# A change to a kernel

A Trainium2 kernel in raw Bass. Each change is traced through the code before it is run; then its result is given, and at the end why.

## The reference

~~~python
import numpy as np
import jax
import jax.numpy as jnp
def _softmax(x, axis=-1):
    return jax.nn.softmax(x, axis=axis)
def _gelu(x):
    return jax.nn.gelu(x, approximate=True)
def _silu(x):
    return jax.nn.silu(x)
def _sigmoid(x):
    return jax.nn.sigmoid(x)
def _layernorm(x, axis=-1, eps=1e-05):
    m = jnp.mean(x, axis=axis, keepdims=True)
    v = jnp.var(x, axis=axis, keepdims=True)
    return (x - m) / jnp.sqrt(v + eps)
def _scatter_add(tgt, idx, src, axis=0):
    return tgt.at[idx].add(src)
def _segment_sum(src, seg, n):
    return jax.ops.segment_sum(src, seg, n)
kernel_name = 'mk_adj_preln_d1_adj_r2_e38114'
def setup_inputs(seed: int=0):
    np.random.seed(seed)
    _w = jnp.asarray
    def _rec_inputs():
        import jax
        import jax.numpy as jnp
        _gk = jax.random.key(seed)
        x = -0.000929 + 1 * jax.random.normal(jax.random.fold_in(_gk, 1), (8192, 128), jnp.float32)
        _w = (1.0 + jnp.arange(8192, dtype=jnp.float32)) ** (-0.5)
        _w = _w / _w.mean()
        _pij = jnp.clip(0.00195312 * _w[:, None] * _w[None, :], 0.0, 1.0)
        _a = jax.random.uniform(jax.random.fold_in(_gk, 2), (8192, 8192)) < _pij
        _a = jnp.logical_or(_a, jnp.eye(8192, dtype=bool))
        _af = _a.astype(jnp.float32)
        _af = _af * jax.random.uniform(jax.random.fold_in(_gk, 3), (8192, 8192), jnp.float32, 0.05, 1)
        adj = _af
        return (x, adj)
    x, adj = _rec_inputs()
    def _L0_gnn_setup():
        import jax, jax.numpy as jnp
        import numpy as np
        N, E, D = (4096, 4096, 128)
        key = jax.random.key(seed)
        k1, k2 = jax.random.split(key)
        X = jax.random.normal(k1, (N, D), dtype=jnp.float32)
        H = jax.random.uniform(k2, (N, E), dtype=jnp.float32)
        return {'X': X, 'H': H}
    _L0_gnn_all = _L0_gnn_setup()
    _L0_gnn_in = {k: v for k, v in _L0_gnn_all.items() if k in ()}
    del _L0_gnn_all
    return {'x': x, 'adj': adj}
def reference(x, adj):
    import jax
    import jax.numpy as jnp
    def _L0_gnn_ref(X, H):
        import jax, jax.numpy as jnp
        import numpy as np
        N, E, D = (4096, 4096, 128)
        msg = jnp.matmul(H.T, X)
        inv_deg = 1.0 / H.sum(axis=0)
        inv_deg = jnp.where(jnp.isinf(inv_deg), 0.0, inv_deg)
        return msg * inv_deg[:, None]
    h = jnp.maximum(_layernorm(x, axis=-1), 0.0)
    x = x + _L0_gnn_ref(h, adj)
    return x
_drawn_inputs = setup_inputs
def setup_inputs(seed=0):
    import zlib
    import numpy as np
    out = dict(_drawn_inputs(seed))
    spreads = {}
    factors = {}
    for name, (base, spread) in spreads.items():
        noise = np.random.default_rng([zlib.crc32(name.encode()), seed]).standard_normal(out[name].shape)
        drawn = base * np.exp(spread * noise) if base else spread * noise
        out[name] = jnp.asarray(drawn.astype(out[name].dtype))
    for name, factor in factors.items():
        out[name] = (out[name] * factor).astype(out[name].dtype)
    return out
~~~

## The kernel

This version passes the check below. Parts that the changes do not touch are left out, as marked.

~~~python
from contextlib import ExitStack
import numpy as np
import concourse.bass as bass
from concourse import mybir
ALU = mybir.AluOpType
ACT = mybir.ActivationFunctionType
F32 = mybir.dt.float32
F32R = mybir.dt.float32r
P = 128
EPS = 1e-5
FLT_MAX = float(np.finfo(np.float32).max)
BANKS = 8
BANK = 512
RAW = 6
RING = 3
SPLIT_BANK0 = 0
WHOLE_BANK0 = 3
DEGREE_BANK0 = 5
TURN_BANK = 7
def build_gnn_kernel(nc: bass.Bass, x: bass.AP, adj: bass.AP, out: bass.AP):
    N, D = x.shape
    TILES = N // P
    GROUP_COLS = 2048
    GROUPS = N // GROUP_COLS
    BLOCKS = GROUP_COLS // P
    SPLIT = (11, 12, 12, 12)
    WHOLE = tuple(BLOCKS - s for s in SPLIT)
    SUM_W = D + 1
    WHOLE_BANKS = 2
    PER_BANK = tuple((-(-w // 2), w // 2) for w in WHOLE)
    PER_ROUND = BANK // P
    ROUNDS = 3
    POOL_BLOCKS = (3, 4, 4, 4)
    MAX_COLS = max(SPLIT) * P
    HEAD = TILES % RAW
    ITERS = TILES // RAW
# ... lines 37 to 41 left out
    def split_cols(g):
        return SPLIT[g] * P
    def pool_cols(g):
        return POOL_BLOCKS[g] * P
    def round_blocks(g, r):
        return range(r * PER_ROUND, min((r + 1) * PER_ROUND, SPLIT[g]))
    def round_cols(g, r):
        return r * BANK, min(BANK, split_cols(g) - r * BANK)
    HALF = HEAD // 2
# ... lines 51 to 56 left out
    with ExitStack() as ctx:
        def sb(name, shape, dt=F32):
            return ctx.enter_context(nc.sbuf_tensor(name, shape, dt))
        def sem(name):
            return ctx.enter_context(nc.semaphore(name))
        adj_raw = sb("adj_raw", [P, RAW, GROUP_COLS])
        adj_hi = sb("adj_hi", [P, RING, MAX_COLS], F32R)
        adj_lo = sb("adj_lo", [P, RING, MAX_COLS], F32R)
# ... lines 65 to 68 left out
        h_fixed = sb("h_fixed", [P, RING, 2, D], F32R)
        deg_pool = sb("deg_pool", [P, 2, max(POOL_BLOCKS) * P])
        deg_dve = sb("deg_dve", [P, 2 * BANK])
        split_sums = sb("split_sums", [P, MAX_COLS])
        whole_sums = sb("whole_sums", [P, WHOLE_BANKS, max(n[0] for n in PER_BANK) * SUM_W])
        identity = sb("identity", [P, P])
# ... lines 75 to 82 left out
        deg_sums = sb("deg_sums", [P, max(SPLIT)])
        deg_seen = sb("deg_seen", [P, PER_ROUND, P])
# ... lines 85 to 88 left out
        sums = ctx.enter_context(nc.psum_tensor("sums", [P, BANKS, BANK], F32))
        adj_landed = [sem(f"adj_landed{k}") for k in range(RAW)]
        x_landed = [sem(f"x_landed{n}") for n in range(len(x_parts) - 1)]
        hi_ready = sem("hi_ready")
        fixed_ready = sem("fixed_ready")
        lo_ready = sem("lo_ready")
        deg_added = sem("deg_added")
        pool_added = sem("pool_added")
        multiplied = sem("multiplied")
        whole_final = sem("whole_final")
        degrees_read = sem("degrees_read")
        degrees_turned = sem("degrees_turned")
        split_final = sem("split_final")
        whole_copied = sem("whole_copied")
        split_copied = sem("split_copied")
        turned = sem("turned")
        round_finished = sem("round_finished")
        half_finished = sem("half_finished")
        whole_finished = sem("whole_finished")
        constants_set = sem("constants_set")
        ones_set = sem("ones_set")
        head_step = sem("head_step")
        head_var_ready = sem("head_var_ready")
        head_rstd_ready = sem("head_rstd_ready")
        head_relu_ready = sem("head_relu_ready")
        head_hi_ready = sem("head_hi_ready")
        head_moments_ready = sem("head_moments_ready")
        head_subtracted = sem("head_subtracted")
# ... lines 117 to 130 left out
        def tile_of(i, k):
            return k if i is None else HEAD + RAW * i + k
        def unit(g, i, k):
            return g * TILES + tile_of(i, k)
        def slot(g, i, k, slots):
            return (g * TILES + (k if i is None else HEAD + k)) % slots
        def uses(g, i, k):
            if i is None:
                return (g * TILES + k) // RAW + 1
            return (g * TILES + HEAD + k) // RAW + i + 1
        def wait_back(eng, semaphore, g, i, k, back):
            if g > 0 or not (i is None or isinstance(i, int)) or tile_of(i, k) >= back:
                eng.wait_ge(semaphore, unit(g, i, k) - back + 1)
        def chunk_tiles(i):
            return (0, HEAD) if i is None else (HEAD + RAW * i, RAW)
        def wait_chunk(eng, semaphore, i):
            eng.wait_ge(semaphore, 1 if i is None else i + 2)
        def wait_scale(eng, semaphore, i):
            eng.wait_ge(semaphore, i + 1)
        def wait_fixed(eng, g, i, k):
            if g == 0 and i is None and k < HALF:
                eng.wait_ge(head_lo_ready, 1)
            else:
                eng.wait_ge(fixed_ready, unit(g, i, k) + 1 - HALF)
        def whole_bank_sums(g, b):
            return sums[:, WHOLE_BANK0 + b, 0:PER_BANK[g][b] * SUM_W]
        def degree_sums(g):
            flat = sums[:, DEGREE_BANK0:DEGREE_BANK0 + 2, :].rearrange("p b c -> p (b c)")
            return flat[:, 0:split_cols(g) - pool_cols(g)]
        def turn_bank(g, r):
            return TURN_BANK if g < GROUPS - 1 else SPLIT_BANK0 + r
        def degree_bank(g, r):
            return TURN_BANK if g < GROUPS - 1 else (TURN_BANK, DEGREE_BANK0, DEGREE_BANK0 + 1)[r]
        @block.sync
        def _(sp):
            def load_adj(g, i, k):
                s = slot(g, i, k, RAW)
                sp.dma_start(adj_raw[:, s, :],
                             adj_tiles[:, tile_of(i, k), g * GROUP_COLS:(g + 1) * GROUP_COLS]
                             ).then_inc(adj_landed[s], 16)
            def reload(g, i, k0, k1):
                for k in range(k0, k1):
                    wait_back(sp, multiplied, g, i, k, RAW)
                    wait_back(sp, deg_added, g, i, k, RAW)
                    wait_back(sp, pool_added, g, i, k, RAW)
                    load_adj(g, i, k)
            def load_x(n):
                rows = slice(x_parts[n], x_parts[n + 1])
                sp.dma_start(x_sb[:, rows, :], x_tiles[:, rows, :]).then_inc(x_landed[n], 16)
            load_x(0)
            reload(0, None, 0, 1)
            load_x(1)
            reload(0, None, 1, HEAD)
            load_x(2)
            reload(0, 0, 0, 2)
            load_x(3)
            reload(0, 0, 2, RAW)
            load_x(4)
            reload(0, 1, 0, 4)
            load_x(5)
            reload(0, 1, 4, RAW)
            reload(0, 2, 0, 1)
            load_x(6)
            reload(0, 2, 1, RAW)
            for n, (i0, i1) in enumerate(x_stretches):
                load_x(7 + n)
                with sp.Fori(i0, i1) as i:
                    reload(0, i, 0, RAW)
            for g in range(1, GROUPS):
                reload(g, None, 0, HEAD)
                with sp.Fori(0, 4) as i:
                    reload(g, i, 0, RAW)
                sp.wait_ge(whole_finished, g)
                sp.wait_ge(round_finished, ROUNDS * g)
                sp.dma_start(out_tiles[:, (g - 1) * BLOCKS:g * BLOCKS, :],
                             x_sb[:, (g - 1) * BLOCKS:g * BLOCKS, :]).then_inc(stored, 16)
                with sp.Fori(4, ITERS) as i:
                    reload(g, i, 0, RAW)
            t0 = (GROUPS - 1) * BLOCKS
            sp.wait_ge(whole_finished, GROUPS)
            t1 = t0 + SPLIT[GROUPS - 1]
            sp.dma_start(out_tiles[:, t1:, :], x_sb[:, t1:, :]).then_inc(stored, 16)
            for r in range(ROUNDS):
                blocks = round_blocks(GROUPS - 1, r)
                for j in range(0, len(blocks), 2):
                    if j + 2 < len(blocks):
                        sp.wait_ge(half_finished, r + 1)
                    else:
                        sp.wait_ge(round_finished, ROUNDS * (GROUPS - 1) + r + 1)
                    rows = slice(t0 + blocks[j], t0 + blocks[j] + 2)
                    sp.dma_start(out_tiles[:, rows, :], x_sb[:, rows, :]).then_inc(stored, 16)
            sp.wait_ge(stored, 16 * (GROUPS + 2 * ROUNDS))
        @block.gpsimd
        def _(pool):
            def add_degrees(g, i, k):
                part = deg_pool[:, g % 2, 0:pool_cols(g)]
                adj_cols = adj_raw[:, slot(g, i, k, RAW), 0:pool_cols(g)]
                if g == 0 and (i is None or isinstance(i, int)):
                    pool.wait_ge(lo_ready, unit(g, i, k) + 1)
                else:
                    pool.wait_ge(adj_landed[slot(g, i, k, RAW)], 16 * uses(g, i, k))
                    wait_back(pool, deg_added, g, i, k, 1)
                    if g == 0 and k == RAW - 1:
                        wait_chunk(pool, h_ready, i + 1)
                if i is None and k == 0:
                    if g >= 2:
                        pool.wait_ge(degrees_turned, ROUNDS * (g - 1))
                    nc.gpsimd.tensor_copy(part, adj_cols).then_inc(pool_added, 1)
                else:
                    wait_back(pool, pool_added, g, i, k, 1)
                    nc.gpsimd.tensor_tensor(part, part, adj_cols, ALU.add).then_inc(pool_added, 1)
            def chunk_scale(i):
                wait_scale(pool, var_ready, i)
                wait_scale(pool, relu_ready, i)
                nc.gpsimd.tensor_tensor(rstd[:, :], var_eps[:, :], minus_half[:, :],
                                        ALU.pow).then_inc(rstd_ready, 1)
                wait_scale(pool, rstd_ready, i)
                nc.gpsimd.tensor_tensor(shift[:, :], neg_mean[:, bass.ds(chunk_tiles(i)[0], RAW)], rstd[:, :],
                                        ALU.mult).then_inc(shift_ready, 1)
            nc.gpsimd.memset(identity[:, :], 0.0).then_inc(constants_set, 1)
            nc.gpsimd.memset(minus_half[:, :], -0.5).then_inc(constants_set, 1)
            pool.wait_ge(constants_set, 2)
# ... lines 253 to 286 left out
        def _(act):
            def sum_rows(i, k0, k1):
                t0 = chunk_tiles(i)[0]
                for k in range(k0, k1):
                    last = nc.scalar.activation(h_all[:, t0 + k, 0:D], x_sb[:, t0 + k, :], ACT.Copy,
                                                scale=-1.0 / D, accum_out=neg_mean[:, t0 + k:t0 + k + 1])
                if k1 == RAW:
                    last.then_inc(sums_ready, 1)
# ... lines 295 to 307 left out
            def normalise(i, k0=0, k1=RAW):
                t0 = chunk_tiles(i)[0]
                for k in range(k0, k1):
                    last = nc.scalar.activation(h_all[:, t0 + k, 0:D], x_sb[:, t0 + k, :], ACT.Relu,
                                                bias=shift[:, k:k + 1], scale=rstd[:, k:k + 1])
                if k1 == RAW:
                    last.then_inc(relu_ready, 1)
            def round_h(i):
                t0, n = chunk_tiles(i)
                nc.scalar.activation(h_rounded[:, 0:n, :], h_all[:, bass.ds(t0, n), 0:D],
                                     ACT.Copy).then_inc(rounded_ready, 1)
            def round_adj(g, i, k):
                s = slot(g, i, k, RING)
                act.wait_ge(adj_landed[slot(g, i, k, RAW)], 16 * uses(g, i, k))
                wait_back(act, multiplied, g, i, k, RING)
                nc.scalar.activation(adj_hi[:, s, 0:split_cols(g)],
                                     adj_raw[:, slot(g, i, k, RAW), 0:split_cols(g)],
                                     ACT.Copy).then_inc(hi_ready, 1)
            def fix_h(g, i, k):
                nc.scalar.activation(h_fixed[:, slot(g, i, k, RING), :, :],
                                     h_parts[:, tile_of(i, k), :, 0:D],
                                     ACT.Copy).then_inc(fixed_ready, 1)
            def round_and_fix(g, i, k):
                round_adj(g, i, k)
                fix_h(g, i, k)
            def copy_whole(g):
# ... lines 334 to 337 left out
                if n0 == n1:
                    nc.scalar.activation(whole_sums[:, :, 0:n0 * SUM_W],
                                         sums[:, WHOLE_BANK0:WHOLE_BANK0 + WHOLE_BANKS, 0:n0 * SUM_W],
                                         ACT.Copy).then_inc(whole_copied, WHOLE_BANKS)
                else:
                    for b in range(WHOLE_BANKS):
                        nc.scalar.activation(whole_sums[:, b, 0:PER_BANK[g][b] * SUM_W],
                                             whole_bank_sums(g, b), ACT.Copy).then_inc(whole_copied, 1)
            def copy_split(g):
                if g > 0:
                    act.wait_ge(turned, ROUNDS * g)
                for r in range(ROUNDS):
                    if r < ROUNDS - 1:
                        act.wait_ge(split_final, (ROUNDS - 1) * g + r + 1)
                    else:
                        act.wait_ge(multiplied, (g + 1) * TILES)
                    c, w = round_cols(g, r)
                    nc.scalar.activation(split_sums[:, c:c + w], sums[:, SPLIT_BANK0 + r, 0:w],
                                         ACT.Copy).then_inc(split_copied, 1)
            def sum_degrees(g, r):
                act.wait_ge(degrees_turned, ROUNDS * g + r + 1)
                if ROUNDS * g + r > 0:
                    act.wait_ge(degrees_read, ROUNDS * g + r)
                if r == 0 and g > 0:
                    act.wait_ge(round_finished, ROUNDS * g)
                for j, b in enumerate(round_blocks(g, r)):
                    last = nc.scalar.activation(deg_seen[:, j, :], sums[:, TURN_BANK, j * P:(j + 1) * P],
                                                ACT.Copy, accum_out=deg_sums[:, b:b + 1])
                last.then_inc(degrees_read, 1)
            def iteration(g, i):
                for k in range(RAW):
                    round_and_fix(g, i, k)
            def first_iteration(i, next_h=False, later_h=False):
                for k in range(RAW):
                    if k == 0:
                        wait_chunk(act, h_ready, i)
                    round_and_fix(0, i, k)
                    if later_h and k < 2:
                        sum_rows(i + 2, 3 * k, 3 * k + 3)
# ... lines 377 to 441 left out
            nc.scalar.activation(h_fixed[:, 0:HALF, 0, :], h_all[:, 0:HALF, 0:D],
                                 ACT.Copy).then_inc(head_hi_ready, 1)
            round_adj(0, None, 0)
            act.wait_ge(relu_ready, 1)
            nc.scalar.activation(h_rounded[:, 0:HALF, :], h_all[:, HALF:HEAD, 0:D],
                                 ACT.Copy).then_inc(rounded_ready, 1)
            round_adj(0, None, 1)
            round_adj(0, None, 2)
# ... lines 450 to 470 left out
                        copy_split(g - 1)
                    round_and_fix(g, None, k)
                sum_degrees(g - 1, 0)
                for k in range(RAW):
                    round_and_fix(g, 0, k)
                    if k == 2 or k == 5:
                        sum_degrees(g - 1, k // 3 + 1)
                with act.Fori(1, ITERS) as i:
                    iteration(g, i)
            copy_split(GROUPS - 1)
        @block.vector
        def _(dve):
            def half(n):
                return range(n * HALF, (n + 1) * HALF)
            def head_moments(n):
                for k in half(n):
                    nc.vector.bn_stats(stats[:, k, :], x_sb[:, k, :]).then_inc(head_step, 1)
            def head_variance(n):
                for j, k in enumerate(half(n)):
                    dve.wait_ge(head_step, HALF * n + j + 1)
                    last = nc.vector.bn_aggr(moments[:, k, :], stats[:, k, :])
                last.then_inc(head_moments_ready, 1)
                dve.wait_ge(head_moments_ready, n + 1)
                nc.vector.tensor_scalar(var_eps[:, n * HALF:(n + 1) * HALF],
                                        moments[:, n * HALF:(n + 1) * HALF, 1], EPS, None,
                                        ALU.add).then_inc(head_var_ready, 1)
            def head_subtract(n):
                for k in half(n):
                    last = nc.vector.tensor_scalar(h_all[:, k, 0:D], x_sb[:, k, :], moments[:, k, 0:1],
                                                   None, ALU.subtract)
                last.then_inc(head_subtracted, 1)
            def head_relu(n, ready):
                dve.wait_ge(head_subtracted, n + 1)
                dve.wait_ge(head_rstd_ready, n + 1)
                for k in half(n):
                    last = nc.vector.tensor_scalar(h_all[:, k, 0:D], h_all[:, k, 0:D],
                                                   rstd[:, k:k + 1], 0.0, ALU.mult, ALU.max)
                last.then_inc(ready, 1)
            def head_lo(to, hi):
                return nc.vector.tensor_tensor(to, h_all[:, 0:HALF, 0:D], hi.bitcast(F32), ALU.subtract)
            def chunk_stats(i):
                t0, n = chunk_tiles(i)
                for k in range(n):
                    last = nc.vector.bn_stats(stats[:, k, :], x_sb[:, t0 + k, :])
                last.then_inc(stats_ready, 1)
            def chunk_moments():
                for k in range(RAW):
                    last = nc.vector.bn_aggr(moments[:, k, :], stats[:, k, :])
                last.then_inc(moments_ready, 1)
            def head_scale(i):
                wait_scale(dve, moments_ready, i)
                if i > 0:
                    wait_scale(dve, rstd_ready, i - 1)
                t0 = chunk_tiles(i)[0]
                nc.vector.tensor_scalar(neg_mean[:, t0:t0 + RAW], moments[:, :, 0], -1.0, None, ALU.mult)
                nc.vector.tensor_scalar(var_eps[:, :], moments[:, :, 1], EPS, None,
                                        ALU.add).then_inc(var_ready, 1)
            def chunk_h_lo(i):
                t0, n = chunk_tiles(i)
                wait_chunk(dve, rounded_ready, i)
                nc.vector.tensor_tensor(h_all[:, bass.ds(t0, n), SUM_W:SUM_W + D],
                                        h_all[:, bass.ds(t0, n), 0:D],
                                        h_rounded[:, 0:n, :].bitcast(F32), ALU.subtract).then_inc(h_ready, 1)
            def second_half_lo():
                dve.wait_ge(rounded_ready, 1)
                nc.vector.tensor_tensor(h_all[:, HALF:HEAD, SUM_W:SUM_W + D], h_all[:, HALF:HEAD, 0:D],
                                        h_rounded[:, 0:HALF, :].bitcast(F32),
                                        ALU.subtract).then_inc(h_ready, 1)
            def split_adj(g, i, k):
                s, raw = slot(g, i, k, RING), slot(g, i, k, RAW)
                dve.wait_ge(hi_ready, unit(g, i, k) + 1)
                wait_back(dve, multiplied, g, i, k, RING)
                cols = split_cols(g)
                nc.vector.tensor_tensor(adj_lo[:, s, 0:cols], adj_raw[:, raw, 0:cols],
                                        adj_hi[:, s, 0:cols].bitcast(F32),
                                        ALU.subtract).then_inc(lo_ready, 1)
            def add_degrees(g, i, k):
                part = degree_sums(g)
                adj_cols = adj_raw[:, slot(g, i, k, RAW), pool_cols(g):split_cols(g)]
                wait_back(dve, deg_added, g, i, k, 1)
                if i is None and k == 0:
                    nc.vector.tensor_copy(part, adj_cols).then_inc(deg_added, 1)
                elif isinstance(i, int) and i == ITERS - 1 and k == RAW - 1:
                    if g > 0:
                        dve.wait_ge(degrees_turned, ROUNDS * g)
                    nc.vector.tensor_tensor(deg_dve[:, 0:split_cols(g) - pool_cols(g)], adj_cols, part,
                                            ALU.add).then_inc(deg_added, 1)
                else:
                    nc.vector.tensor_tensor(part, adj_cols, part, ALU.add).then_inc(deg_added, 1)
            steps = [0]
            def step(instruction):
                steps[0] += 1
                instruction.then_inc(inv_step, 1)
                dve.wait_ge(inv_step, steps[0])
            def inverse(reciprocals, b0, blocks):
                def used(values):
                    return values[:, b0:b0 + blocks]
                reciprocals(used(inv_deg))
                step(nc.vector.tensor_scalar(used(inv_clamped), used(inv_deg), FLT_MAX, -FLT_MAX,
                                             ALU.min, ALU.max))
                step(nc.vector.tensor_tensor(used(inv_finite), used(inv_deg), used(inv_clamped),
                                             ALU.is_equal))
                step(nc.vector.tensor_tensor(used(inv_used), used(inv_clamped), used(inv_finite),
                                             ALU.mult))
            def finish_block(g, b, total):
                rows = g * BLOCKS + b
                return nc.vector.scalar_tensor_tensor(
                    out=x_sb[:, rows, :], in0=total, scalar=inv_used[:, b:b + 1], in1=x_sb[:, rows, :],
                    op0=ALU.mult, op1=ALU.add)
            def finish_whole(g, bank_sums):
                whole = [bank_sums(b).rearrange("p (j w) -> p j w", w=SUM_W) for b in range(WHOLE_BANKS)]
                n0 = PER_BANK[g][0]
                def reciprocals(to):
                    nc.vector.reciprocal(to[:, 0:n0], whole[0][:, :, D])
                    step(nc.vector.reciprocal(to[:, n0:], whole[1][:, :, D]))
                inverse(reciprocals, SPLIT[g], WHOLE[g])
                for j in range(WHOLE[g]):
                    last = finish_block(g, SPLIT[g] + j, whole[j // n0][:, j % n0, 0:D])
                last.then_inc(whole_finished, 1)
            def inverse_split(g):
                def reciprocals(to):
                    dve.wait_ge(degrees_read, ROUNDS * (g + 1))
                    step(nc.vector.reciprocal(to, deg_sums[:, 0:SPLIT[g]]))
                inverse(reciprocals, 0, SPLIT[g])
            def finish_round(g, r):
                dve.wait_ge(turned, ROUNDS * g + r + 1)
                for j, b in enumerate(round_blocks(g, r)):
                    last = finish_block(g, b, sums[:, turn_bank(g, r), j * P:(j + 1) * P])
                    if g == GROUPS - 1 and j == 1:
                        last.then_inc(half_finished, 1)
                last.then_inc(round_finished, 1)
            def finish_during(g, t):
                if t == 2:
                    dve.wait_ge(whole_copied, WHOLE_BANKS * (g + 1))
                    finish_whole(g, lambda b: whole_sums[:, b, 0:PER_BANK[g][b] * SUM_W])
                if t == 11:
                    inverse_split(g)
                if t in (13, 17, 21):
                    finish_round(g, (t - 13) // 4)
            def iteration(g, i, finish=False):
                for k in range(RAW):
                    split_adj(g, i, k)
                    add_degrees(g, i, k)
                    if finish:
                        finish_during(g - 1, HEAD + RAW * i + k)
            def first_iteration(i, next_h=False, later_h=False):
                for k in range(RAW):
                    split_adj(0, i, k)
                    add_degrees(0, i, k)
                    if next_h and k == 4:
                        chunk_h_lo(i + 1)
            nc.vector.memset(h_all[:, :, D:D + 1], 1.0).then_inc(ones_set, 1)
            dve.wait_ge(x_landed[0], 16)
            head_moments(0)
            head_variance(0)
# ... lines 626 to 629 left out
            head_subtract(1)
            dve.wait_ge(head_hi_ready, 1)
            head_lo(h_fixed[:, 0:HALF, 1, :], h_fixed[:, 0:HALF, 0, :]).then_inc(head_lo_ready, 1)
            head_lo(h_all[:, 0:HALF, SUM_W:SUM_W + D], h_fixed[:, 0:HALF, 0, :])
            head_relu(1, relu_ready)
            split_adj(0, None, 0)
            second_half_lo()
            dve.wait_ge(x_landed[1], 16)
            chunk_stats(0)
            dve.wait_ge(stats_ready, 1)
            chunk_moments()
            head_scale(0)
# ... lines 642 to 645 left out
            split_adj(0, None, 3)
            dve.wait_ge(x_landed[2], 16)
            chunk_stats(1)
            chunk_h_lo(0)
            split_adj(0, 0, 0)
            dve.wait_ge(stats_ready, 2)
            chunk_moments()
            head_scale(1)
# ... lines 654 to 699 left out
                    split_adj(g, None, k)
                    add_degrees(g, None, k)
                    finish_during(g - 1, k)
                for i in range(3):
                    iteration(g, i, finish=True)
                with dve.Fori(3, ITERS - 1) as i:
                    iteration(g, i)
                iteration(g, ITERS - 1)
            g = GROUPS - 1
            for r in range(ROUNDS):
                dve.wait_ge(degrees_turned, ROUNDS * g + r + 1)
                blocks = round_blocks(g, r)
                turned_degrees = sums[:, degree_bank(g, r), 0:len(blocks) * P]
                nc.vector.tensor_reduce(deg_sums[:, blocks.start:blocks.stop],
                                        turned_degrees.rearrange("p (j c) -> p j c", c=P),
                                        mybir.AxisListType.X, ALU.add).then_inc(degrees_read, 1)
            inverse_split(g)
            dve.wait_ge(whole_final, GROUPS)
            finish_whole(g, lambda b: whole_bank_sums(g, b))
            for r in range(ROUNDS):
                finish_round(g, r)
        @block.tensor
        def _(pe):
            WARM_UP = 14
            def nothing(j):
                pass
            def multiply_whole(g, i, k, first, last):
                if first and g > 0:
                    pe.wait_ge(whole_copied, WHOLE_BANKS * g)
                raw, t = slot(g, i, k, RAW), tile_of(i, k)
                for b in range(WHOLE_BANKS):
                    for j in range(PER_BANK[g][b]):
                        c = split_cols(g) + (b * PER_BANK[g][0] + j) * P
                        mm = nc.tensor.matmul(sums[:, WHOLE_BANK0 + b, j * SUM_W:(j + 1) * SUM_W],
                                              adj_raw[:, raw, c:c + P], h_all[:, t, 0:SUM_W],
                                              start=first and j == 0, stop=last, skip_group_check=True)
                if last:
                    mm.then_inc(whole_final, 1)
            def multiply_split(g, i, k, first, last, between=nothing):
                s = slot(g, i, k, RING)
                h_hi, h_low = h_fixed[:, s, 0, :], h_fixed[:, s, 1, :]
                products = ((h_hi, adj_hi), (h_low, adj_hi), (h_hi, adj_lo))
                if last:
                    order = [(p, b) for b in range(ROUNDS) for p in range(3)]
                else:
                    order = [(p, b) for p in range(3) for b in range(ROUNDS)]
                for j, (p, b) in enumerate(order):
                    weights, moving = products[p]
                    if first and g > 0 and p == 0:
                        pe.wait_ge(split_copied, ROUNDS * (g - 1) + b + 1)
                    if j == order.index((2, 0)):
                        pe.wait_ge(lo_ready, unit(g, i, k) + 1)
                    c, w = round_cols(g, b)
                    mm = nc.tensor.matmul(sums[:, SPLIT_BANK0 + b, 0:w], weights, moving[:, s, c:c + w],
                                          start=first and p == 0, stop=last and p == 2,
                                          skip_group_check=True)
                    if last and p == 2 and b < ROUNDS - 1:
                        mm.then_inc(split_final, 1)
                    between(j)
                return mm
            def multiply(g, i, k, first=False, last=False, between=nothing):
                if g == 0 and i is None:
                    if k == 0:
                        pe.wait_ge(head_relu_ready, 1)
                    if k == HALF:
                        wait_chunk(pe, relu_ready, None)
                elif g == 0 and k == 0:
                    wait_chunk(pe, relu_ready, i)
                if g == 0 and (i is None or isinstance(i, int) and i < 3):
                    pe.wait_ge(adj_landed[slot(g, i, k, RAW)], 16 * uses(g, i, k))
                    multiply_whole(g, i, k, first, last)
                    pe.wait_ge(hi_ready, unit(g, i, k) + 1)
                else:
                    pe.wait_ge(hi_ready, unit(g, i, k) + 1)
                    multiply_whole(g, i, k, first, last)
                wait_fixed(pe, g, i, k)
                multiply_split(g, i, k, first, last, between).then_inc(multiplied, 1)
            def degree_block(g, b):
                return (deg_pool[:, g % 2, b * P:(b + 1) * P] if b < POOL_BLOCKS[g]
                        else deg_dve[:, (b - POOL_BLOCKS[g]) * P:(b - POOL_BLOCKS[g] + 1) * P])
            def turn_degrees(g, r, j):
                if j == 0 and r == 0:
                    pe.wait_ge(deg_added, (g + 1) * TILES)
                    pe.wait_ge(pool_added, (g + 1) * TILES)
                    if g > 0:
                        pe.wait_ge(round_finished, ROUNDS * g)
                if j == 0 and r > 0 and g < GROUPS - 1:
                    pe.wait_ge(degrees_read, ROUNDS * g + r)
                b = round_blocks(g, r)[j]
                mm = nc.tensor.transpose(sums[:, degree_bank(g, r), j * P:(j + 1) * P], degree_block(g, b),
                                         identity[:, :])
                if b == round_blocks(g, r)[-1]:
                    mm.then_inc(degrees_turned, 1)
            def turn_block(g, r, j):
                b = round_blocks(g, r)[j]
                if j == 0:
                    pe.wait_ge(split_copied, ROUNDS * g + r + 1)
                    if g < GROUPS - 1 and r == 0:
                        pe.wait_ge(degrees_read, ROUNDS * (g + 1))
                    if g < GROUPS - 1 and r > 0:
                        pe.wait_ge(round_finished, ROUNDS * g + r)
                mm = nc.tensor.transpose(sums[:, turn_bank(g, r), j * P:(j + 1) * P],
                                         split_sums[:, b * P:(b + 1) * P], identity[:, :])
                if b == round_blocks(g, r)[-1]:
                    mm.then_inc(turned, 1)
            def finish_between(g, t):
                def between(j):
                    if t in (1, 4, 7) and j < len(round_blocks(g, t // 3)):
                        turn_degrees(g, t // 3, j)
                    if t in (10, 14, 18) and j < len(round_blocks(g, (t - 10) // 4)):
                        turn_block(g, (t - 10) // 4, j)
                return between
            def between_last_but_one(j):
                if 3 <= j < 3 + ROUNDS:
                    for d in range(len(round_blocks(GROUPS - 1, j - 3))):
                        turn_degrees(GROUPS - 1, j - 3, d)
            def between_last(j):
                if j == 5:
                    for d in range(PER_ROUND):
                        turn_block(GROUPS - 1, 0, d)
            pe.wait_ge(ones_set, 2)
            for _ in range(WARM_UP):
                mm = nc.tensor.matmul(sums[:, TURN_BANK, 0:P], identity[:, :], identity[:, :],
                                      start=True, stop=True, skip_group_check=True)
            for g in range(GROUPS):
                for k in range(HEAD):
                    multiply(g, None, k, first=(k == 0),
                             between=finish_between(g - 1, k) if g > 0 else nothing)
                for i in range(3):
                    for k in range(RAW):
                        multiply(g, i, k, between=(finish_between(g - 1, HEAD + RAW * i + k) if g > 0
                                                   else nothing))
                with pe.Fori(3, ITERS - 1) as i:
                    for k in range(RAW):
                        multiply(g, i, k)
                for k in range(RAW - 1):
                    multiply(g, ITERS - 1, k,
                             between=between_last_but_one if g == GROUPS - 1 and k == RAW - 2 else nothing)
                multiply(g, ITERS - 1, RAW - 1, last=True,
                         between=between_last if g == GROUPS - 1 else nothing)
            for r in range(1, ROUNDS):
                for j in range(len(round_blocks(GROUPS - 1, r))):
                    turn_block(GROUPS - 1, r, j)
_INS = ["x", "adj"]
_OUTS = [((8192, 128), "float32")]
def kernel(**inputs):
    import numpy as _np
    import concourse.bacc as _bacc
    from concourse import mybir as _mybir
    from concourse.bass_utils import run_bass_kernel_spmd as _run
    nc = _bacc.Bacc("TRN2", target_bir_lowering=False, num_devices=1)
    arrays, args = {}, []
    for name in _INS:
        a = _np.ascontiguousarray(inputs[name])
        arrays[f"in_{name}_dram"] = a
        args.append(nc.dram_tensor(f"in_{name}_dram", a.shape, _mybir.dt.from_np(a.dtype), kind="ExternalInput").ap())
    for i, (shape, dtype) in enumerate(_OUTS):
        dt = _mybir.dt.from_np(_np.dtype(dtype))
        args.append(nc.dram_tensor(f"out_{i}_dram", shape, dt, kind="ExternalOutput").ap())
    build_gnn_kernel(nc, *args)
    r = _run(nc, [arrays], core_ids=[0])
    return r.results[0]["out_0_dram"]
~~~

## The check

Each version is built for the chip and then run in the instruction-level simulator with its race detector on. The run must end, and the outputs must be finite and agree with the reference within bounds. A version can fail by a data race, a semaphore race, a deadlock, NaN or inf, wrong values, a read of memory that it has not written, or a refusal by the build. The simulator fills memory that was never written with NaN and refuses most reads of bytes that still belong to an earlier tile. The race detector takes semaphore waits and drains, with what follows from them, as order. Queue order serves between TensorE's matmuls and transposes, except in the row-tile case below; on another engine it does not order a compute instruction's write after an earlier compute instruction's read, whatever the distance. It also counts as data races, when nothing orders them, two engines on one PSUM bank and 32-partition quadrant, reads included; two matmuls from different row tiles of one tiling mode into one bank and quadrant; and two Pool instructions in which different Q7 cores both read or both write the same 16 partitions, the cores being counted from each operand's start partition. A wait on an engine's compute instruction covers its earlier compute instructions. Most reads of SBUF or PSUM bytes last written under another tensor's name are refused, padding included.

## Change 1, to the kernel above

~~~diff
--- before.py
+++ after.py
@@ -104,6 +104,9 @@
         turned = sem("turned")
         round_finished = sem("round_finished")
         half_finished = sem("half_finished")
+        last_final = sem("last_final")
+        last_copied = sem("last_copied")
+        last_turned = sem("last_turned")
         whole_finished = sem("whole_finished")
         constants_set = sem("constants_set")
         ones_set = sem("ones_set")
@@ -158,7 +161,8 @@
             flat = sums[:, DEGREE_BANK0:DEGREE_BANK0 + 2, :].rearrange("p b c -> p (b c)")
             return flat[:, 0:split_cols(g) - pool_cols(g)]
         def turn_bank(g, r):
-            return TURN_BANK if g < GROUPS - 1 else SPLIT_BANK0 + r
+            return TURN_BANK if g < GROUPS - 1 or r == ROUNDS - 1 else SPLIT_BANK0 + r
+        LAST_PARTS = [(0, 0, BANK), (1, 0, BANK), (2, 0, BANK // 2), (2, BANK // 2, BANK // 2)]
         def degree_bank(g, r):
             return TURN_BANK if g < GROUPS - 1 else (TURN_BANK, DEGREE_BANK0, DEGREE_BANK0 + 1)[r]
         @block.sync
@@ -361,9 +365,16 @@
                 if r == 0 and g > 0:
                     act.wait_ge(round_finished, ROUNDS * g)
                 for j, b in enumerate(round_blocks(g, r)):
-                    last = nc.scalar.activation(deg_seen[:, j, :], sums[:, TURN_BANK, j * P:(j + 1) * P],
+                    last = nc.scalar.activation(deg_seen[:, j, :], sums[:, degree_bank(g, r), j * P:(j + 1) * P],
                                                 ACT.Copy, accum_out=deg_sums[:, b:b + 1])
                 last.then_inc(degrees_read, 1)
+            def copy_last():
+                act.wait_ge(turned, ROUNDS * (GROUPS - 1))
+                for n, (bank, c, w) in enumerate(LAST_PARTS):
+                    act.wait_ge(last_final, n + 1)
+                    nc.scalar.activation(split_sums[:, bank * BANK + c:bank * BANK + c + w],
+                                         sums[:, SPLIT_BANK0 + bank, c:c + w],
+                                         ACT.Copy).then_inc(last_copied, 1)
             def iteration(g, i):
                 for k in range(RAW):
                     round_and_fix(g, i, k)
@@ -477,7 +488,9 @@
                         sum_degrees(g - 1, k // 3 + 1)
                 with act.Fori(1, ITERS) as i:
                     iteration(g, i)
-            copy_split(GROUPS - 1)
+            for r in range(ROUNDS - 1):
+                sum_degrees(GROUPS - 1, r)
+            copy_last()
         @block.vector
         def _(dve):
             def half(n):
@@ -593,8 +606,11 @@
                     step(nc.vector.reciprocal(to, deg_sums[:, 0:SPLIT[g]]))
                 inverse(reciprocals, 0, SPLIT[g])
             def finish_round(g, r):
-                dve.wait_ge(turned, ROUNDS * g + r + 1)
+                if g < GROUPS - 1:
+                    dve.wait_ge(turned, ROUNDS * g + r + 1)
                 for j, b in enumerate(round_blocks(g, r)):
+                    if g == GROUPS - 1 and (j == 0 or r == ROUNDS - 1 and j == 2):
+                        dve.wait_ge(last_turned, r + 1 + j // 2)
                     last = finish_block(g, b, sums[:, turn_bank(g, r), j * P:(j + 1) * P])
                     if g == GROUPS - 1 and j == 1:
                         last.then_inc(half_finished, 1)
@@ -706,22 +722,21 @@
                     iteration(g, i)
                 iteration(g, ITERS - 1)
             g = GROUPS - 1
-            for r in range(ROUNDS):
-                dve.wait_ge(degrees_turned, ROUNDS * g + r + 1)
-                blocks = round_blocks(g, r)
-                turned_degrees = sums[:, degree_bank(g, r), 0:len(blocks) * P]
-                nc.vector.tensor_reduce(deg_sums[:, blocks.start:blocks.stop],
-                                        turned_degrees.rearrange("p (j c) -> p j c", c=P),
-                                        mybir.AxisListType.X, ALU.add).then_inc(degrees_read, 1)
-            inverse_split(g)
             dve.wait_ge(whole_final, GROUPS)
             finish_whole(g, lambda b: whole_bank_sums(g, b))
+            dve.wait_ge(degrees_turned, ROUNDS * GROUPS)
+            blocks = round_blocks(g, ROUNDS - 1)
+            turned_degrees = sums[:, degree_bank(g, ROUNDS - 1), 0:len(blocks) * P]
+            nc.vector.tensor_reduce(deg_sums[:, blocks.start:blocks.stop],
+                                    turned_degrees.rearrange("p (j c) -> p j c", c=P),
+                                    mybir.AxisListType.X, ALU.add).then_inc(degrees_read, 1)
+            inverse_split(g)
             for r in range(ROUNDS):
                 finish_round(g, r)
         @block.tensor
         def _(pe):
             WARM_UP = 14
-            def nothing(j):
+            def nothing():
                 pass
             def multiply_whole(g, i, k, first, last):
                 if first and g > 0:
@@ -735,7 +750,7 @@
                                               start=first and j == 0, stop=last, skip_group_check=True)
                 if last:
                     mm.then_inc(whole_final, 1)
-            def multiply_split(g, i, k, first, last, between=nothing):
+            def multiply_split(g, i, k, first, last):
                 s = slot(g, i, k, RING)
                 h_hi, h_low = h_fixed[:, s, 0, :], h_fixed[:, s, 1, :]
                 products = ((h_hi, adj_hi), (h_low, adj_hi), (h_hi, adj_lo))
@@ -755,9 +770,8 @@
                                           skip_group_check=True)
                     if last and p == 2 and b < ROUNDS - 1:
                         mm.then_inc(split_final, 1)
-                    between(j)
                 return mm
-            def multiply(g, i, k, first=False, last=False, between=nothing):
+            def multiply(g, i, k, first=False, last=False, behind_whole=nothing):
                 if g == 0 and i is None:
                     if k == 0:
                         pe.wait_ge(head_relu_ready, 1)
@@ -772,8 +786,9 @@
                 else:
                     pe.wait_ge(hi_ready, unit(g, i, k) + 1)
                     multiply_whole(g, i, k, first, last)
+                behind_whole()
                 wait_fixed(pe, g, i, k)
-                multiply_split(g, i, k, first, last, between).then_inc(multiplied, 1)
+                multiply_split(g, i, k, first, last).then_inc(multiplied, 1)
             def degree_block(g, b):
                 return (deg_pool[:, g % 2, b * P:(b + 1) * P] if b < POOL_BLOCKS[g]
                         else deg_dve[:, (b - POOL_BLOCKS[g]) * P:(b - POOL_BLOCKS[g] + 1) * P])
@@ -802,21 +817,57 @@
                                          split_sums[:, b * P:(b + 1) * P], identity[:, :])
                 if b == round_blocks(g, r)[-1]:
                     mm.then_inc(turned, 1)
-            def finish_between(g, t):
-                def between(j):
-                    if t in (1, 4, 7) and j < len(round_blocks(g, t // 3)):
-                        turn_degrees(g, t // 3, j)
-                    if t in (10, 14, 18) and j < len(round_blocks(g, (t - 10) // 4)):
-                        turn_block(g, (t - 10) // 4, j)
-                return between
-            def between_last_but_one(j):
-                if 3 <= j < 3 + ROUNDS:
-                    for d in range(len(round_blocks(GROUPS - 1, j - 3))):
-                        turn_degrees(GROUPS - 1, j - 3, d)
-            def between_last(j):
-                if j == 5:
-                    for d in range(PER_ROUND):
-                        turn_block(GROUPS - 1, 0, d)
+            def finish_behind(g, t):
+                def behind_whole():
+                    if t in (1, 4, 7):
+                        for j in range(len(round_blocks(g, t // 3))):
+                            turn_degrees(g, t // 3, j)
+                    if t in (10, 14, 18):
+                        for j in range(len(round_blocks(g, (t - 10) // 4))):
+                            turn_block(g, (t - 10) // 4, j)
+                return behind_whole
+            def turn_last(n):
+                bank, c, w = LAST_PARTS[n]
+                pe.wait_ge(last_copied, n + 1)
+                if bank == ROUNDS - 1:
+                    pe.wait_ge(degrees_read, ROUNDS * (GROUPS - 1) + 1)
+                for j in range(c // P, (c + w) // P):
+                    b = bank * PER_ROUND + j
+                    mm = nc.tensor.transpose(sums[:, turn_bank(GROUPS - 1, bank), j * P:(j + 1) * P],
+                                             split_sums[:, b * P:(b + 1) * P], identity[:, :])
+                mm.then_inc(last_turned, 1)
+            def multiply_last_part(n):
+                bank, c, w = LAST_PARTS[n]
+                g, i = GROUPS - 1, ITERS - 1
+                for k in (RAW - 2, RAW - 1):
+                    s = slot(g, i, k, RING)
+                    if n == 0:
+                        wait_fixed(pe, g, i, k)
+                    for p, (weights, moving) in enumerate(((0, adj_hi), (1, adj_hi), (0, adj_lo))):
+                        if n == 0 and p == 2:
+                            pe.wait_ge(lo_ready, unit(g, i, k) + 1)
+                        mm = nc.tensor.matmul(sums[:, SPLIT_BANK0 + bank, c:c + w],
+                                              h_fixed[:, s, weights, :],
+                                              moving[:, s, bank * BANK + c:bank * BANK + c + w],
+                                              start=False, stop=k == RAW - 1 and p == 2,
+                                              skip_group_check=True)
+                mm.then_inc(last_final, 1)
+            def multiply_last_two():
+                g, i = GROUPS - 1, ITERS - 1
+                for k in (RAW - 2, RAW - 1):
+                    pe.wait_ge(hi_ready, unit(g, i, k) + 1)
+                    multiply_whole(g, i, k, False, k == RAW - 1)
+                for r in range(ROUNDS):
+                    for d in range(len(round_blocks(g, r))):
+                        turn_degrees(g, r, d)
+                multiply_last_part(0)
+                multiply_last_part(1)
+                turn_last(0)
+                multiply_last_part(2)
+                turn_last(1)
+                multiply_last_part(3)
+                turn_last(2)
+                turn_last(3)
             pe.wait_ge(ones_set, 2)
             for _ in range(WARM_UP):
                 mm = nc.tensor.matmul(sums[:, TURN_BANK, 0:P], identity[:, :], identity[:, :],
@@ -824,22 +875,21 @@
             for g in range(GROUPS):
                 for k in range(HEAD):
                     multiply(g, None, k, first=(k == 0),
-                             between=finish_between(g - 1, k) if g > 0 else nothing)
+                             behind_whole=finish_behind(g - 1, k) if g > 0 else nothing)
                 for i in range(3):
                     for k in range(RAW):
-                        multiply(g, i, k, between=(finish_between(g - 1, HEAD + RAW * i + k) if g > 0
+                        multiply(g, i, k, behind_whole=(finish_behind(g - 1, HEAD + RAW * i + k) if g > 0
                                                    else nothing))
                 with pe.Fori(3, ITERS - 1) as i:
                     for k in range(RAW):
                         multiply(g, i, k)
-                for k in range(RAW - 1):
-                    multiply(g, ITERS - 1, k,
-                             between=between_last_but_one if g == GROUPS - 1 and k == RAW - 2 else nothing)
-                multiply(g, ITERS - 1, RAW - 1, last=True,
-                         between=between_last if g == GROUPS - 1 else nothing)
-            for r in range(1, ROUNDS):
-                for j in range(len(round_blocks(GROUPS - 1, r))):
-                    turn_block(GROUPS - 1, r, j)
+                if g < GROUPS - 1:
+                    for k in range(RAW):
+                        multiply(g, ITERS - 1, k, last=(k == RAW - 1))
+                else:
+                    for k in range(RAW - 2):
+                        multiply(g, ITERS - 1, k)
+                    multiply_last_two()
 _INS = ["x", "adj"]
 _OUTS = [((8192, 128), "float32")]
 def kernel(**inputs):
~~~

### Trace

1. Hunks in order.
 - Semaphores `last_final`, `last_copied`, `last_turned` are added.
 - `turn_bank(3, 2)` becomes bank 7. `LAST_PARTS` names bank 0, bank 1 and two 256-column halves of bank 2.
 - `sum_degrees` reads `degree_bank(g, r)`. `copy_last` is added on ScalarE.
 - ScalarE's tail becomes `sum_degrees(3, 0)`, `sum_degrees(3, 1)`, `copy_last`, in place of `copy_split(3)`.
 - `finish_round` waits on `last_turned` for g = 3.
 - VectorE's tail runs `finish_whole` first, then reduces only round 2.
 - The `between` hook becomes `behind_whole`. `finish_behind`, `turn_last`, `multiply_last_part` and `multiply_last_two` are added, and the last two tiles of g = 3 go through the new path.

2. Sizes. TILES = 64, HEAD = 4, ITERS = 10. In group 3, SPLIT is 12, so each of the three rounds has four blocks; WHOLE is 4 and POOL_BLOCKS is 4. The last two tiles are units 254 and 255. No SBUF tensor is added.

3. Does anything hang because `multiplied` stops at 254? The last call to `multiply` in g = 3 is k = 3, unit 253.
 - `round_adj` of unit 255 needs `multiplied` at 253, and `split_adj` the same.
 - The last reload, unit 255 with back 6, needs 250.
 - The wait for 256 was in `copy_split(3)`, which is removed.
 - For g < 3 the last tile still goes through `multiply`, so 64, 128 and 192 are reached.
 No hang here.

4. `behind_whole` for earlier groups. At t = 1 of g = 1, `turn_degrees(0, 0, j)` waits `deg_added` 64 and `pool_added` 64, both produced by group 0's tiles. Rounds 1 and 2 wait `degrees_read` 1 and 2, which ScalarE gives in its iteration 0 (at k = 2 for `sum_degrees(g - 1, 1)`). Could ScalarE be waiting on the same PE tile? `sum_degrees(0, 0)` stands after the head's four roundings and needs `degrees_turned` 1, from PE tile 1. Tile 1 needs only `hi_ready` of its own unit, and `round_adj` for tile 3 needs tile 0 multiplied. PE proceeds.
 At t = 10 `turn_block` waits `split_copied` 1 and `degrees_read` 3; ScalarE's third sum follows k = 5 of iteration 0, which is tile 9, and needs multiplication only up to tile 6. That closes without a cycle.

5. Degrees of group 3. `turn_degrees(3, r, d)` waits `deg_added` 256, `pool_added` 256 and `round_finished` 9, then writes banks 7, 5 and 6. The final degree addition moves banks 5 and 6 into `deg_dve`, 1024 columns wide, which `2 * BANK` holds; the `deg_added` wait orders that read before the overwrite.
 ScalarE reads bank 7 after `degrees_turned` 10 and bank 5 after 11. VectorE reads bank 6 after 12. Three engines are on different banks. The columns of `deg_sums` are 0 to 7 from ScalarE and 8 to 11 from VectorE, so they are disjoint.

6. Who raises `degrees_read` now? Before, all three increments in g = 3 came from VectorE, after its wait for 9 in `inverse_split(2)`. Now ScalarE gives two, `last.then_inc(degrees_read, 1)` in rounds 0 and 1, and VectorE's `tensor_reduce` gives one. The count starts at 9 and the total of 12 satisfies `inverse_split(3)`, since that wait needs every increment.
 The intermediate wait is different. `sum_degrees(3, 1)` has `act.wait_ge(degrees_read, ROUNDS * g + r)`, which is 10.

7. Can VectorE's increment meet that 10? VectorE's path is `whole_final` 4, `finish_whole`, `degrees_turned` 12, `tensor_reduce`. PE issues all twelve `turn_degrees` without a `degrees_read` wait, because `g < GROUPS - 1` excludes g = 3. So `degrees_turned` 12 does not depend on `sum_degrees(3, 0)`, and neither does `whole_final`. VectorE can raise 9 to 10 while ScalarE's round 0 is still running.
 Then the 10 does not tell ScalarE that its own round 0 finished, although `deg_seen[:, j, :]` is rewritten by round 1. Two unordered increments on two engines can meet one wait. This is a semaphore race by structure, whatever the usual timing.

8. PE also waits `degrees_read` 10, in `turn_last(2)`, before writing bank 7. It first waits `last_copied` 3, and `copy_last` stands behind both sums on ScalarE, so that wait covers the read of bank 7. The loose count is harmless for this access.

9. The split accumulation. `multiply_last_part(0)` waits `wait_fixed` and `lo_ready` for both tiles; later parts rely on the same queue. Ring slots of units 254 and 255 are 2 and 0, still intact because no later unit overwrites them. Each part adds six products with `start=False`, so the bits set earlier in the group make them accumulate. Values are right.

10. Bank 2 in halves. PE order is part 2, `turn_last(1)`, part 3, `turn_last(2)`. `turn_last(1)` waits only `last_copied` 2. ScalarE's third copy begins at `last_final` 3 and reads bank 2, columns 0 to 255, while part 3 writes bank 2, columns 256 to 511. The wait for `last_copied` 3 comes only afterwards, in `turn_last(2)`.
 The Trainium skill's PSUM page says two engines on the same bank and quadrant collide even at disjoint columns. So a PSUM conflict is also present.

11. Bank 7 in halves repeats it. VectorE reads blocks 0 and 1 after `last_turned` 3, and `turn_last(3)` writes blocks 2 and 3 of bank 7 after `last_copied` 4 and `degrees_read` 10, neither of which covers those reads. A second conflict of the same kind.

12. Which is met first in the run? The `degrees_read` increments follow the degree transposes, before ScalarE enters `copy_last`. VectorE needs only `finish_whole` (four blocks) and a reduction of 512 columns. The bank 2 pair comes after both ScalarE sums, two copies and three parts of six matmuls. The ambiguous `degrees_read` is therefore probably reached earlier.

13. The remaining output path: `half_finished` is raised at j = 1 and `round_finished` at the last block, so the output DMA waits keep their counts of 1 to 3 and 10 to 12. `last_turned` waits 1, 2, 3, 4 match the four parts.

14. Forecast. A failure is expected. Ranked first is the semaphore race on `degrees_read`, where ScalarE's wait for 10 can be met by ScalarE or VectorE. Close behind are the unordered accesses to the halves of bank 2 and of bank 7, which would be reported as a data race if the detector passes over the semaphore.

Verdict before the run: it fails with a semaphore race (chance of passing: 4 in 100).

### Result

The version failed with a semaphore race.

~~~text
SemaphoreRace: DVE (I-3336) increments semaphore 122:degrees_read from 11 to 12 and is not ordered after Activation (I-2273)'s wait for it >= 10, which can be met by Activation (I-2270) (incremented it to 10) and also by this update: on hardware the wait may pass after either.
~~~

## Trying a fix

Step 7 found it: DVE (I-3336) is the `tensor_reduce` raising `degrees_read` 11 to 12, Activation (I-2270) is round 0, and I-2273 waits for 10 in `sum_degrees(3, 1)`. VectorE must wait for 11. Steps 10 and 11 need order on bank 2 and another bank than 7.

~~~diff
--- before.py
+++ after.py
@@ -161,6 +161,7 @@
             flat = sums[:, DEGREE_BANK0:DEGREE_BANK0 + 2, :].rearrange("p b c -> p (b c)")
             return flat[:, 0:split_cols(g) - pool_cols(g)]
-        def turn_bank(g, r):
-            return TURN_BANK if g < GROUPS - 1 or r == ROUNDS - 1 else SPLIT_BANK0 + r
+        def turn_bank(g, r, j=0):
+            own = g == GROUPS - 1 and (r < ROUNDS - 1 or j >= PER_ROUND // 2)
+            return SPLIT_BANK0 + r if own else TURN_BANK
         LAST_PARTS = [(0, 0, BANK), (1, 0, BANK), (2, 0, BANK // 2), (2, BANK // 2, BANK // 2)]
         def degree_bank(g, r):
@@ -612,5 +613,5 @@
                     if g == GROUPS - 1 and (j == 0 or r == ROUNDS - 1 and j == 2):
                         dve.wait_ge(last_turned, r + 1 + j // 2)
-                    last = finish_block(g, b, sums[:, turn_bank(g, r), j * P:(j + 1) * P])
+                    last = finish_block(g, b, sums[:, turn_bank(g, r, j), j * P:(j + 1) * P])
                     if g == GROUPS - 1 and j == 1:
                         last.then_inc(half_finished, 1)
@@ -726,4 +727,5 @@
             finish_whole(g, lambda b: whole_bank_sums(g, b))
             dve.wait_ge(degrees_turned, ROUNDS * GROUPS)
+            dve.wait_ge(degrees_read, ROUNDS * GROUPS - 1)
             blocks = round_blocks(g, ROUNDS - 1)
             turned_degrees = sums[:, degree_bank(g, ROUNDS - 1), 0:len(blocks) * P]
@@ -834,5 +836,5 @@
                 for j in range(c // P, (c + w) // P):
                     b = bank * PER_ROUND + j
-                    mm = nc.tensor.transpose(sums[:, turn_bank(GROUPS - 1, bank), j * P:(j + 1) * P],
+                    mm = nc.tensor.transpose(sums[:, turn_bank(GROUPS - 1, bank, j), j * P:(j + 1) * P],
                                              split_sums[:, b * P:(b + 1) * P], identity[:, :])
                 mm.then_inc(last_turned, 1)
@@ -866,6 +868,6 @@
                 multiply_last_part(2)
                 turn_last(1)
+                turn_last(2)
                 multiply_last_part(3)
-                turn_last(2)
                 turn_last(3)
             pe.wait_ge(ones_set, 2)
~~~

VectorE's increment now follows both of ScalarE's, so no wait for 10 can count it. `turn_last(2)` waits for the third copy before part 3 writes bank 2, and blocks 2 and 3 turn into bank 2 after the fourth copy, while VectorE reads bank 7. The new waits form no cycle: ScalarE's two sums need nothing from VectorE's tail. The risk left is another conflict in the new tail that the early stop hid, or one resting on left-out lines. Chance of passing: 87 in 100.

The patched version passed the check.

The run confirms the patch as a whole; no run tested the bank hunks alone, and the patched version was not run on a chip. It cures the fault. The reduction gives up overlap with `sum_degrees(3, 1)`: waiting for 10 would order the increment, and a semaphore of its own is another cure. PE gives up multiplying part 3 during the third copy; the four parts stay.

## Why change 1 failed

The deciding rule is this: an increment that a `>=` wait did not count, but that can also meet it, must be ordered after that wait, or after the increments that it counted. VectorE's was ordered after neither. Before the change VectorE made all three increments of group 3, and ScalarE's waits on this semaphore stopped at 8.

On a chip, an early pass would free only round 1's writes of `deg_seen`, which no printed line reads; `degrees_turned` 11 still guards bank 5, and the old wait for 12 needs every increment. From the printed code the reported race is therefore a checker objection, not run on a chip. The version's separate bank conflicts would harm one, by the PSUM page.

The trace in hindsight. Steps 6 and 7 decided it and hold.

Step 4's "Tile 1 needs only `hi_ready`" is false: the tile also waits `fixed_ready` and `lo_ready`, and its transposes wait `deg_added` and `pool_added` 64. Its claim that ScalarE gives `degrees_read` 1 and 2 in iteration 0 is false for the 1: `sum_degrees(0, 0)` gives it after the head's roundings, before iteration 0. The third sum also needs more than multiplication up to tile 6, since it waits `degrees_turned` 3, from the transposes in tile 7; that is still before tile 10. Step 4 also leaned on the partly left-out ScalarE head.

Step 12's "before ScalarE enters `copy_last`" is false for VectorE's increment: nothing orders it so.

Steps 10 and 11 hold in the code, though no run reported either conflict.

To carry over. When part of a reduction moves to another engine but keeps the old semaphore, check every intermediate wait on it: if the second engine's increment is ordered neither after that wait nor after the increments it counts, the count no longer identifies its producer, even though a wait for the full total stays sound.
